# A change to a kernel

A Trainium2 kernel in raw Bass. Each change is traced through the code before it is run; then its result is given, and at the end why.

## The inputs

From the reference program:

~~~python
kernel_name = 'mk_dlrm_tower_d1_rec_r8_1a7abc'
~~~

The reference program's inputs, by name, type and shape:

~~~text
dense_ctx: float32 [512, 16]
ids: int32 [512, 39]
tbl_0: float32 [12500, 16]
tbl_1: float32 [12500, 16]
tbl_2: float32 [1250, 16]
tbl_3: float32 [1250, 16]
tbl_4: float32 [1000, 16]
tbl_5: float32 [1000, 16]
tbl_6: float32 [1250, 16]
tbl_7: float32 [125000, 16]
tbl_8: float32 [12500, 16]
tbl_9: float32 [1250, 16]
tbl_10: float32 [1250, 16]
tbl_11: float32 [1000, 16]
tbl_12: float32 [1250, 16]
tbl_13: float32 [1250, 16]
tbl_14: float32 [125000, 16]
tbl_15: float32 [1000, 16]
tbl_16: float32 [12500, 16]
tbl_17: float32 [1250, 16]
tbl_18: float32 [1250, 16]
tbl_19: float32 [125000, 16]
tbl_20: float32 [125000, 16]
tbl_21: float32 [1250, 16]
tbl_22: float32 [12500, 16]
tbl_23: float32 [12500, 16]
tbl_24: float32 [125000, 16]
tbl_25: float32 [12500, 16]
tbl_26: float32 [12500, 16]
tbl_27: float32 [12500, 16]
tbl_28: float32 [1250, 16]
tbl_29: float32 [125000, 16]
tbl_30: float32 [12500, 16]
tbl_31: float32 [125000, 16]
tbl_32: float32 [1000, 16]
tbl_33: float32 [1000, 16]
tbl_34: float32 [125000, 16]
tbl_35: float32 [1250, 16]
tbl_36: float32 [125000, 16]
tbl_37: float32 [125000, 16]
tbl_38: float32 [12500, 16]
W_top1: float32 [400, 512]
b_top1: float32 [512]
W_top2: float32 [512, 256]
b_top2: float32 [256]
W_top3: float32 [256, 1]
L0_rec_W0: float32 [128, 1521]
L0_rec_b0: float32 [128]
L0_rec_W1: float32 [128, 4992]
L0_rec_b1: float32 [128]
L0_rec_W2: float32 [128, 4992]
L0_rec_b2: float32 [128]
~~~

## The kernel

This version passes the check below.

~~~python
from contextlib import ExitStack
import numpy as np
import concourse.bass as bass
from concourse import mybir
F32 = mybir.dt.float32
F32R = mybir.dt.float32r
I32 = mybir.dt.int32
U32 = mybir.dt.uint32
ALU = mybir.AluOpType
ACT = mybir.ActivationFunctionType
AX = mybir.AxisListType
P = 128
B, F, D, H = 512, 39, 16, 128
FI, FO = 4, -(-F // 4)
FP = FI * FO
F1 = F + 1
CB = P // FI
COLS = CB * D
CHUNKS = B // CB
GB = P // D
GROUPS = CB // GB
R0 = F + 1
K0 = 3 * R0
T0 = (F // 2 + 1 + 2) // 3
SEGMENTS = 4
FT = P // D
XB = 3
TURN_0 = 2
WARM = 3
HID1, HID2, DENSE = 512, 256, 16
XT = 4
W1_PARTS = 3
W2_PARTS = 13
RING = 3
STACK = 32 * 2 + DENSE
C_MASK = 0
C_ID = C_MASK + GB
C_ALL = C_ID + P
JB = 4
OWNERS = "ADADAADADA"
BLOCKS = len(OWNERS)
HALF = BLOCKS // 2
NA, ND = OWNERS.count("A"), OWNERS.count("D")
NA0, ND0 = OWNERS[:HALF].count("A"), OWNERS[:HALF].count("D")
YA, YD = 4, 2
assert NA * GROUPS % YA == 0 and ND * GROUPS % YD == 0 and JB * BLOCKS >= F > JB * (BLOCKS - 1)
CHAINS = 2
STEPS = JB * ND
S_HALF = JB * NA0
S_CHAIN = F - STEPS
S_SUM = S_CHAIN + CHAINS
SLOTS = S_SUM + 1
L0_TILES, L0_PRODS = 4, 2
L0_AFTER = ((0, 3), (0, 8), (1, 3), (1, 8), (2, 3), (2, 8), (3, 1))
L0_AFTER_0 = ((1, 3), (1, 6), (1, 9), (2, 2), (2, 5), (2, 8), (3, 1))
G_AFTER, TURN_1 = 6, (0, 8)
SUM_DIMS, SPLIT_X1 = (2, 0), (3, 0)
DIAG_AFTER = {1: 0, 3: 1, 5: 2, 6: 3}
GATHERS_AFTER = (1, 1, 1, 1, 1, 2, 3)
SPLIT, SPLIT_FROM = tuple(range(T0)), 2
HIGH_AFTER = {0: (3, 4), 1: (0, 0), 2: (0, 5), 3: (1, 0), 4: (1, 5), 5: (2, 0), 6: (2, 5)}
assert sum(GATHERS_AFTER) == FO
def lay_after(prev):
    return (2, 1)
def turn_after(prev):
    return (3, 1)
def segments(i):
    ends = [F - 3 * i + F * u for u in range(SEGMENTS - 1)]
    return [((3 * i + a) % F, a, b) for a, b in zip([0] + ends, ends + [K0])]
def fields_of(q):
    return range(JB * q, min(JB * q + JB, F))
def slot_of(q):
    return JB * OWNERS[:q].count("A")
def uses_before(i, ring, x):
    if i >= ring:
        return T0 * x + i - ring + 1
    return 0 if isinstance(x, int) and x == 0 else T0 * (x - 1) + range(i, T0, ring)[-1] + 1
def splits_before(x, k):
    return len(SPLIT) * (x - SPLIT_FROM) + k
def products_free(x, i):
    if i >= L0_PRODS:
        px, pi = x, i - L0_PRODS
    else:
        px, pi = x - 1, range(i, T0, L0_PRODS)[-1]
    if px >= SPLIT_FROM and pi in SPLIT:
        return "split", splits_before(px, SPLIT.index(pi)) + 1
    return "plain", T0 * px + pi + 1
def halves_free(x, i):
    k = SPLIT.index(i)
    if k >= L0_PRODS:
        return T0 * x + SPLIT[k - L0_PRODS] + 1
    return T0 * (x - 1) + SPLIT[range(k, len(SPLIT), L0_PRODS)[-1]] + 1
def wait_done(engine, semaphore, count):
    if not (isinstance(count, int) and count <= 0):
        engine.wait_ge(semaphore, count)
def build(nc, a):
    ctx = ExitStack()
    with ctx:
        def sb(name, shape, dt=F32):
            return ctx.enter_context(nc.sbuf_tensor(name, shape, dt))
        def ps(name, shape=(P, 512), dt=F32):
            return ctx.enter_context(nc.psum_tensor(name, list(shape), dt))
        def sem(name):
            return ctx.enter_context(nc.semaphore(name))
        const = sb("const", [P, C_ALL])
        rows = sb("rows", [P, CHUNKS, FO], I32)
        first_row = sb("first_row", [P, FO], I32)
        emb = sb("emb", [P, 2, FO * D])
        xt = sb("xt", [P, 2, P])
        x0 = sb("x0", [XB * F, COLS])
        x0t = sb("x0t", [P, XT, GROUPS * F1])
        w0_z = sb("w0_z", [P, T0, H])
        w0 = w0_z[0:K0, :, :]
        w1h = sb("w1h", [P, F * H], F32R)
        w1l = sb("w1l", [P, F * H], F32R)
        w2 = sb("w2", [P, F, H])
        x0a = sb("x0a", [K0, COLS])
        tiles = sb("tiles", [K0, L0_TILES, COLS])
        prod0 = sb("prod0", [K0, L0_PRODS, COLS])
        w0h = sb("w0h", [K0, len(SPLIT), H], F32R)
        w0l = sb("w0l", [K0, len(SPLIT), H], F32R)
        prod0h = sb("prod0h", [K0, L0_PRODS, COLS], F32R)
        prod0l = sb("prod0l", [K0, L0_PRODS, COLS], F32R)
        x1 = sb("x1", [P, COLS])
        x1h = sb("x1h", [P, 2, COLS], F32R)
        x1l = sb("x1l", [P, 2, COLS], F32R)
        prods = sb("prods", [P, H, SLOTS])
        b1 = sb("b1", [P, H])
        chain = sb("chain", [P, CHAINS, H])
        x2t = sb("x2t", [P, 2, H])
        diag = sb("diag", [P, 2, GB, F1])
        gram = sb("gram", [P, F1, B])
        wt3 = sb("wt3", [P, HID2 // P])
        bias = sb("bias", [P, 2])
        bias2d = sb("bias2d", [P, 1])
        bt1 = sb("bt1", [P, HID1 // P])
        bt2 = sb("bt2", [P, HID2 // P])
        z_tiles = B // H
        z = w0_z[:, 0:z_tiles, :].rearrange("p i n -> p (i n)")
        w0ab = gram[0:K0, 0:4, :].rearrange("p j b -> p (j b)")[:, 0:2 * T0 * H].rearrange("p (i n) -> p i n", i=2)
        after = prods[:, :, :].rearrange("p h s -> p (h s)")
        assert SLOTS * H >= 2 * HID1 + HID1 // P * HID2
        wt1 = after[:, 0:2 * HID1].rearrange("p (i n) -> p i n", i=2)
        wt2 = after[:, 2 * HID1:2 * HID1 + HID1 // P * HID2].rearrange("p (i n) -> p i n", i=HID1 // P)
        wt1_0 = x1[:, :]
        wt1d_raw, dense_raw = x0a[0:STACK, :], tiles[0:STACK, 0, :]
        wt1d, dense = prod0h[0:STACK, 0, :], prod0l[0:STACK, 0, :]
        first_split = RING * B // H
        near = F - first_split
        split = near + 2 * COLS // H
        whole = F - split
        def flat(x):
            return x[:, :, :].rearrange("p i n -> p (i n)")
        def w2_halves(i):
            if i < near:
                cols = slice((first_split + i) * H, (first_split + i + 1) * H)
                return w1h[:, cols], w1l[:, cols]
            cols = slice((i - near) * H, (i - near + 1) * H)
            return flat(x1h)[:, cols], flat(x1l)[:, cols]
        def gram_halves(i):
            cols = slice(i % RING * B, (i % RING + 1) * B)
            return w1h[:, cols], w1l[:, cols]
        def w2_pieces():
            rows = w2[:, whole:F, :].rearrange("p j h -> p (j h)")
            return ((rows[:, 0:near * H], w1h[:, first_split * H:], w1l[:, first_split * H:]),
                    (rows[:, near * H:], flat(x1h), flat(x1l)))
        y = prod0[0:1, 0, :]
        h1, h2, z1 = gram[:, 0:4, :], gram[:, 4:6, :], gram[:, 6, :]
        scratch = nc.dram_tensor("x0_rows", (CHUNKS, FP, COLS), F32, kind="Internal").ap()
        acc0, misc = ps("acc0"), ps("misc")
        ya = [ps(f"ya{i}") for i in range(YA)]
        yd = [ps(f"yd{i}") for i in range(YD)]
        ids_in, const_in, w0_in, w2_in = (sem(n) for n in ("ids_in", "const_in", "w0_in", "w2_in"))
        w1_in = [sem(f"w1_in{i}") for i in range(W1_PARTS)]
        zeroed, dense_in, dense_high, dense_ready = (sem(n) for n in ("zeroed", "dense_in", "dense_high", "dense_ready"))
        w2h_ready, w2_split = sem("w2h_ready"), sem("w2_split")
        gram_high, gram_low, l2_done = sem("gram_high"), sem("gram_low"), sem("l2_done")
        bias_in, mlp0_in, mlp_in, out_done = sem("bias_in"), sem("mlp0_in"), sem("mlp_in"), sem("out_done")
        gathered = [sem(f"gathered{i}") for i in range(2)]
        tile_in = [sem(f"tile_in{i}") for i in range(L0_TILES)]
        bias2d_ready = sem("bias2d_ready")
        w0_ready = sem("w0_ready")
        w1h_ready, w1_split = sem("w1h_ready"), sem("w1_split")
        rows_ready = sem("rows_ready")
        ones_ready = sem("ones_ready")
        x0_in = sem("x0_in")
        lay_done, x0_ready = sem("lay_done"), sem("x0_ready")
        scratch_in = sem("scratch_in")
        x0a_in = sem("x0a_in")
        w0h_ready, w0_split = sem("w0h_ready"), sem("w0_split")
        prod0_high, prod0_split = sem("prod0_high"), sem("prod0_split")
        prod0_ready, l0_done = sem("prod0_ready"), sem("l0_done")
        x1_ready = sem("x1_ready")
        x1h_ready, x1_first, x1_split = sem("x1h_ready"), sem("x1_first"), sem("x1_split")
        z_sums, z_adds = sem("z_sums"), sem("z_adds")
        ya_ready, yd_ready = sem("ya_ready"), sem("yd_ready")
        ya_used, yd_used = sem("ya_used"), sem("yd_used")
        sums_done = sem("sums_done")
        x0t_done, x0t_ready = sem("x0t_done"), sem("x0t_ready")
        diag_ready = sem("diag_ready")
        g_done, g_ready = sem("g_done"), sem("g_ready")
        tail_mm, tail_act = sem("tail_mm"), sem("tail_act")
        def chunk_rows(c):
            return scratch[bass.ds(c, 1), :, :].rearrange("c r n -> (c r) n")
        def turned(c):
            return x0t[:, bass.ds(c & (XT - 1), 1), :].rearrange("p c n -> p (c n)")
        w1_raw = w2[:, :, :].rearrange("p j h -> p (j h)")
        def w1_part(i):
            return slice(i * F // W1_PARTS * H, (i + 1) * F // W1_PARTS * H)
        def load_x0a(engine, x):
            for u in range(3):
                engine.dma_start(x0a[u * R0:(u + 1) * R0, :], chunk_rows(x)[0:R0, :]).then_inc(x0a_in, 16)
        def load_tile(engine, x, i):
            wait_done(engine, prod0_ready, uses_before(i, L0_TILES, x))
            for row, a, b in segments(i):
                engine.dma_start(tiles[a:b, i % L0_TILES, :],
                                 chunk_rows(x)[row:row + b - a, :]).then_inc(tile_in[i % L0_TILES], 16)
        def multiply0(engine, x, i):
            if i == 0:
                engine.wait_ge(x0a_in, 3 * 16 * (x + 1))
            slot = i % L0_TILES
            engine.wait_ge(tile_in[slot], 16 * SEGMENTS * (x * len(range(slot, T0, L0_TILES)) + i // L0_TILES + 1))
            kind, count = products_free(x, i)
            wait_done(engine, prod0_split if kind == "split" else l0_done, count)
            engine.tensor_tensor(prod0[:, i % L0_PRODS, :], tiles[:, slot, :], x0a[:, :],
                                 ALU.mult).then_inc(prod0_ready, 1)
        hid, hid2 = (acc0, ya[0], ya[1], ya[2]), (yd[1], ya[3])
        block = ctx.enter_context(nc.Block())
        @block.sync
        def _(sp):
            def store_x0(x):
                sp.wait_ge(x0_ready, x + 1)
                by_row = chunk_rows(x).rearrange("(f o) n -> f (o n)", f=FI)
                for i, cols in enumerate((slice(0, FT * COLS), slice(FT * COLS, FO * COLS))):
                    sp.dma_start(by_row[:, cols].rearrange("f (p b) -> p f b", b=CB),
                                 xt[0:(cols.stop - cols.start) // CB, i, :].rearrange("p (f b) -> p f b", f=FI),
                                 ).then_inc(scratch_in, 16)
            def load_x0(x):
                sp.wait_ge(scratch_in, 2 * 16 * (x + 1))
                wait_done(sp, x0t_done, x)
                for g in range(XB):
                    sp.dma_start(x0[g * F:(g + 1) * F, 0:COLS - g], chunk_rows(x)[0:F, g:COLS]).then_inc(x0_in, 16)
            def load_layer0(x, nxt):
                sp.wait_ge(scratch_in, 2 * 16 * (x + 1))
                wait_done(sp, prod0_ready, T0 * x)
                load_x0a(sp, x)
                for i in range(T0):
                    load_tile(sp, x, i)
                if nxt:
                    store_x0(x + 1)
                    load_x0(x + 1)
            sp.dma_start(rows[:, :, :], a["ids"]).then_inc(ids_in, 16)
            for i in range(W1_PARTS):
                sp.dma_start(w1_raw[:, w1_part(i)], a["w1"].rearrange("p j h -> p (j h)")[:, w1_part(i)]
                             ).then_inc(w1_in[i], 16)
            sp.dma_start(const[:, :], a["const"]).then_inc(const_in, 16)
            sp.dma_start(w0ab, a["w0ab"]).then_inc(w0_in, 16)
            sp.dma_start(b1[:, :], a["b1"].rearrange("(o h) -> o h", o=1).to_broadcast([P, H])
                         ).then_inc(bias_in, 16)
            for i, name in enumerate(("b0", "b2")):
                sp.dma_start(bias[:, i:i + 1], a[name].rearrange("(p o) -> p o", o=1)).then_inc(bias_in, 16)
            store_x0(0)
            sp.wait_ge(scratch_in, 2 * 16)
            load_tile(sp, 0, 0)
            load_tile(sp, 0, 2)
            load_x0(0)
            for i in range(L0_TILES, T0):
                load_tile(sp, 0, i)
            store_x0(1)
            load_x0(1)
            load_layer0(1, True)
            sp.wait_ge(w1_split, W1_PARTS)
            for x in range(2, CHUNKS):
                load_layer0(x, x + 1 < CHUNKS)
                if x - 2 < W2_PARTS:
                    part = slice((x - 2) * F // W2_PARTS, (x - 1) * F // W2_PARTS)
                    sp.dma_start(w2[:, part, :], a["w2"][:, part, :]).then_inc(w2_in, 16)
            sp.dma_start(wt3[:, :], a["w_top3"]).then_inc(mlp_in, 16)
            sp.dma_start(bt1[:, :], a["b_top1"]).then_inc(mlp_in, 16)
            sp.dma_start(bt2[:, :], a["b_top2"]).then_inc(mlp_in, 16)
            sp.wait_ge(zeroed, 2)
            for row in range(0, STACK, 32):
                sp.dma_start(x0a[row:row + DENSE, :], a["W_top1"][3 * H:, :]).then_inc(dense_in, 16)
                sp.dma_start(tiles[row:row + DENSE, 0, :], a["dense_t"]).then_inc(dense_in, 16)
            sp.wait_ge(x1_split, CHUNKS)
            sp.wait_ge(z_sums, CHUNKS)
            sp.dma_start(wt1_0, a["W_top1"][0:H, :]).then_inc(mlp0_in, 16)
            sp.wait_ge(sums_done, 2 * GROUPS * CHUNKS)
            sp.dma_start(wt1, a["W_top1"][H:3 * H, :].rearrange("(i p) n -> p i n", p=P)).then_inc(mlp_in, 16)
            sp.dma_start(wt2, a["W_top2"].rearrange("(i p) n -> p i n", p=P)).then_inc(mlp_in, 16)
            sp.wait_ge(tail_act, 8)
            sp.dma_start(a["out"].rearrange("b o -> o b"), y).then_inc(out_done, 16)
            sp.wait_ge(out_done, 16)
        @block.gpsimd
        def _(pool):
            def gather(c, fo_range):
                wait_done(pool, lay_done, c - 1)
                for fo in fo_range:
                    pool.indirect_dma_start(
                        emb[:, c % 2, fo * D:(fo + 1) * D], None, a["tables"],
                        bass.IndirectOffsetOnAxis(ap=rows[:, c, fo:fo + 1].bitcast(U32), axis=0),
                    ).then_inc(gathered[c % 2], 16)
            def block_diagonal(c, g):
                n = GROUPS * c + g
                pool.wait_ge(x0t_ready, c + 1)
                wait_done(pool, g_done, n - 1)
                row = x0t[:, c % XT, g * F1:(g + 1) * F1].rearrange("p (o j) -> p o j", o=1)
                mask = const[:, C_MASK:C_MASK + GB].rearrange("p (b o) -> p b o", o=1)
                pool.tensor_tensor(diag[:, n % 2, :, :], row.to_broadcast([P, GB, F1]),
                                   mask.to_broadcast([P, GB, F1]), ALU.mult).then_inc(diag_ready, 1)
            def sum_dims_last():
                pool.wait_ge(x1h_ready, CHUNKS)
                terms, count = x1[:, :].rearrange("p (g d b) -> p g d b", g=GROUPS, d=D), D
                while count > 2:
                    count //= 2
                    pool.tensor_tensor(terms[:, :, 0:count, :], terms[:, :, 0:count, :], terms[:, :, count:2 * count, :],
                                       ALU.add).then_inc(z_adds, 1)
                    pool.wait_ge(z_adds, {8: 1, 4: 2, 2: 3}[count])
                out = z[:, (CHUNKS - 1) * CB:].rearrange("p (g b) -> p g b", g=GROUPS)
                pool.tensor_tensor(out, terms[:, :, 0, :], terms[:, :, 1, :], ALU.add).then_inc(z_sums, 1)
            def clear_dense():
                pool.wait_ge(prod0_ready, T0 * CHUNKS)
                pool.memset(wt1d_raw, 0.0).then_inc(zeroed, 1)
                pool.memset(dense_raw, 0.0).then_inc(zeroed, 1)
            def split_dense():
                pool.wait_ge(dense_high, 2)
                pool.wait_ge(diag_ready, GROUPS * (CHUNKS - 1) + 2)
                for i, (raw, halves, row) in enumerate(((x0a[:, :], wt1d, 32), (tiles[:, 0, :], dense, 64))):
                    low = slice(row, row + DENSE)
                    pool.tensor_tensor(halves[low, :], raw[low, :], halves[low, :].bitcast(F32),
                                       ALU.subtract).then_inc(dense_ready, 1)
                    pool.wait_ge(dense_ready, i + 1)
            def split_product(x, i):
                k = SPLIT.index(i)
                pool.wait_ge(prod0_high, splits_before(x, k) + 1)
                pool.wait_ge(prod0_ready, T0 * x + i + 1)
                wait_done(pool, l0_done, halves_free(x, i))
                pool.tensor_tensor(prod0l[:, k % L0_PRODS, :], prod0[:, i % L0_PRODS, :],
                                   prod0h[:, k % L0_PRODS, :].bitcast(F32), ALU.subtract).then_inc(prod0_split, 1)
            pool.wait_ge(ids_in, 2 * 16)
            base = first_row[:, :].rearrange("p (o f) -> p o f", o=1)
            pool.tensor_tensor(rows[:, 0:1, :], rows[:, 0:1, :], base, ALU.add).then_inc(rows_ready, 1)
            pool.wait_ge(rows_ready, 1)
            gather(0, range(FO))
            pool.tensor_tensor(rows[:, 1:, :], rows[:, 1:, :], base.to_broadcast([P, CHUNKS - 1, FO]), ALU.add).then_inc(rows_ready, 1)
            pool.wait_ge(rows_ready, 2)
            gather(1, range(1))
            pool.memset(x0t[:, :, :].rearrange("p c (g j) -> p (c g) j", j=F1)[:, :, F:F1], 1.0).then_inc(ones_ready, 1)
            pool.wait_ge(const_in, 16)
            pool.wait_ge(ones_ready, 1)
            gather(1, range(1, FO))
            gather(2, range(FO))
            for c in range(CHUNKS):
                for i in range(T0):
                    if c + 1 < CHUNKS:
                        multiply0(pool, c + 1, i)
                        if c + 1 >= SPLIT_FROM and i - 1 in SPLIT:
                            split_product(c + 1, i - 1)
                        if c + 1 >= SPLIT_FROM and i == T0 - 1:
                            split_product(c + 1, i)
                    if i in DIAG_AFTER and i < T0 - 1:
                        block_diagonal(c, DIAG_AFTER[i])
                    if c == CHUNKS - 1 and i == 2:
                        sum_dims_last()
                    if c == CHUNKS - 1 and i == 3:
                        split_dense()
                    if c + 3 < CHUNKS:
                        gather(c + 3, range(sum(GATHERS_AFTER[:i]), sum(GATHERS_AFTER[:i + 1])))
                    if i == T0 - 1:
                        block_diagonal(c, DIAG_AFTER[i])
                if c == CHUNKS - 2:
                    clear_dense()
        @block.tensor
        def _(pe):
            def lay_out(c):
                pe.wait_ge(gathered[c % 2], 16 * FO * (c // 2 + 1))
                pe.transpose(misc[:, 0:P], emb[:, c % 2, 0:P], const[:, C_ID:C_ID + P])
                pe.transpose(misc[0:FO * D - P, P:2 * P], emb[:, c % 2, P:FO * D], const[:, C_ID:C_ID + P]
                             ).then_inc(lay_done, 1)
            def turn_x0(c):
                pe.wait_ge(x0_in, 16 * XB * (c + 1))
                by_group = x0[:, :].rearrange("p (n g) -> p g n", g=GROUPS)
                pe.transpose(misc[:, 0:XB * F], by_group[:, 0, :], const[0:XB * F, C_ID:C_ID + XB * F])
                pe.transpose(misc[:, XB * F:GROUPS * F], by_group[0:F, XB, :], const[0:F, C_ID:C_ID + F]
                             ).then_inc(x0t_done, 1)
            def layer0(x, i):
                first, last = i == 0, i == T0 - 1
                if first:
                    wait_done(pe, x1_ready, x)
                if x >= SPLIT_FROM and i in SPLIT:
                    k = SPLIT.index(i)
                    high, low = prod0h[:, k % L0_PRODS, :], prod0l[:, k % L0_PRODS, :]
                    pe.wait_ge(prod0_split, splits_before(x, k) + 1)
                    pe.matmul(acc0[:, :], w0h[:, k, :], high, start=first, stop=False)
                    pe.matmul(acc0[:, :], w0l[:, k, :], high, start=False, stop=False)
                    pe.matmul(acc0[:, :], w0h[:, k, :], low, start=False, stop=last).then_inc(l0_done, 1)
                else:
                    pe.wait_ge(prod0_ready, T0 * x + i + 1)
                    pe.matmul(acc0[:, :], w0[:, i, :], prod0[:, i % L0_PRODS, :],
                              start=first, stop=last).then_inc(l0_done, 1)
            def gram_group(n, g):
                pe.wait_ge(sums_done, 2 * n + 2)
                pe.wait_ge(diag_ready, n + 1)
                wait_done(pe, g_ready, n)
                pe.matmul(misc[:, 0:GB * F1], x2t[:, g % 2, :],
                          diag[:, g % 2, :, :].rearrange("p b j -> p (b j)"),
                          start=True, stop=True).then_inc(g_done, 1)
            def layer1_block(c, g, q):
                n = GROUPS * c + g
                k = OWNERS[:q].count(OWNERS[q])
                if OWNERS[q] == "A":
                    out, ready = ya[(NA * g + k) % YA], ya_ready
                    wait_done(pe, ya_used, NA * n + k - YA + 1)
                else:
                    out, ready = yd[(ND * g + k) % YD], yd_ready
                    wait_done(pe, yd_used, JB * (ND * n + k - YD + 1))
                fields = fields_of(q)
                cols = slice(fields[0] * H, (fields[-1] + 1) * H)
                xs, out = slice(g * P, (g + 1) * P), out[:, 0:len(fields) * H]
                pe.matmul(out, x1h[:, c % 2, xs], w1h[:, cols], start=True, stop=False)
                pe.matmul(out, x1h[:, c % 2, xs], w1l[:, cols], start=False, stop=False)
                pe.matmul(out, x1l[:, c % 2, xs], w1h[:, cols], start=False, stop=True).then_inc(ready, 1)
            def chunk(c, prev, nxt, lay):
                l0_after = L0_AFTER if prev else L0_AFTER_0
                for g in range(GROUPS):
                    if g == 0 and not prev:
                        pe.wait_ge(x1_first, 1)
                    if g == (0 if prev else 1):
                        pe.wait_ge(x1_split, c + 1)
                    for q in range(BLOCKS):
                        layer1_block(c, g, q)
                        if nxt and (g, q) in l0_after:
                            layer0(c + 1, l0_after.index((g, q)))
                        if not prev and (g, q) == TURN_1:
                            pe.wait_ge(x0_ready, 2)
                            turn_x0(1)
                        if lay and (g, q) == lay_after(prev):
                            pe.wait_ge(x0t_ready, c + 2)
                            wait_done(pe, g_ready, GROUPS * c + g - 1)
                            lay_out(c + 2)
                        if lay and (g, q) == turn_after(prev):
                            pe.wait_ge(x0_ready, c + 3)
                            wait_done(pe, g_ready, GROUPS * c + g - 1)
                            turn_x0(c + 2)
                        if q == G_AFTER and (g or prev):
                            if not prev and g == 1:
                                pe.wait_ge(x0t_ready, 2)
                            if lay and g == lay_after(prev)[0]:
                                pe.wait_ge(x0_ready, c + 3)
                            if lay and g == turn_after(prev)[0]:
                                pe.wait_ge(x0t_ready, c + 3)
                            gram_group(GROUPS * c + g - 1, (g - 1) % GROUPS)
            pe.wait_ge(const_in, 16)
            lay_out(0)
            pe.wait_ge(x0_ready, 1)
            pe.wait_ge(w0_ready, 1)
            pe.wait_ge(w1_in[0], 16)
            pe.wait_ge(scratch_in, 2 * 16)
            for _ in range(WARM):
                pe.matmul(ya[YA - 1][:, :], const[:, C_ID:C_ID + P], w1_raw[:, 0:COLS], start=True, stop=True)
            for i in range(T0):
                layer0(0, i)
                if i == TURN_0:
                    turn_x0(0)
            pe.wait_ge(x0t_ready, 1)
            lay_out(1)
            pe.wait_ge(w1_split, W1_PARTS)
            chunk(0, False, True, True)
            pe.wait_ge(w0_split, 1)
            for c in range(1, CHUNKS - 2):
                chunk(c, True, True, True)
            chunk(CHUNKS - 2, True, True, False)
            chunk(CHUNKS - 1, True, False, False)
            def hidden1_early(m):
                pe.matmul(hid[m][:, :], wt1_0[:, m * P:(m + 1) * P], z[:, :], start=True, stop=False)
            pe.wait_ge(mlp0_in, 16)
            pe.wait_ge(z_sums, CHUNKS)
            hidden1_early(0)
            pe.wait_ge(ya_used, NA * GROUPS * CHUNKS - 2)
            hidden1_early(1)
            pe.wait_ge(ya_used, NA * GROUPS * CHUNKS)
            hidden1_early(2)
            hidden1_early(3)
            pe.wait_ge(dense_ready, 2)
            for m, out in enumerate(hid):
                pe.matmul(out[:, :], wt1d[:, m * P:(m + 1) * P], dense, start=False, stop=False)
            gram_group(GROUPS * CHUNKS - 1, GROUPS - 1)
            l2 = yd[0]
            pe.wait_ge(w2_in, 16 * W2_PARTS)
            pe.wait_ge(g_ready, GROUPS * CHUNKS)
            for j in range(whole):
                pe.matmul(l2[:, :], w2[:, j, :], gram[:, j, :], start=(j == 0), stop=False)
            for i in range(split):
                (wh, wl), (gh, gl) = w2_halves(i), gram_halves(i)
                pe.wait_ge(w2h_ready, 1 + (i >= near))
                pe.wait_ge(gram_high, i + 1)
                pe.matmul(l2[:, :], wh, gh, start=False, stop=False)
                pe.wait_ge(w2_split, 1 + (i >= near))
                pe.matmul(l2[:, :], wl, gh, start=False, stop=False)
                pe.wait_ge(gram_low, i + 1)
                pe.matmul(l2[:, :], wh, gl, start=False, stop=(i == split - 1)).then_inc(l2_done, 1)
            pe.wait_ge(mlp_in, 5 * 16)
            for m, out in enumerate(hid):
                pe.matmul(out[:, :], wt1[:, 0, m * P:(m + 1) * P], gram[:, F, :], start=False, stop=False)
            pe.wait_ge(tail_act, 1)
            for m, out in enumerate(hid):
                pe.matmul(out[:, :], wt1[:, 1, m * P:(m + 1) * P], z1,
                          start=False, stop=True).then_inc(tail_mm, 1)
            for m, out in enumerate(hid2):
                for i in range(HID1 // P):
                    pe.wait_ge(tail_act, 2 + i)
                    mm = pe.matmul(out[:, :], wt2[:, i, m * P:(m + 1) * P], h1[:, i, :],
                                   start=(i == 0), stop=(i == HID1 // P - 1))
                mm.then_inc(tail_mm, 1)
            for i in range(HID2 // P):
                pe.wait_ge(tail_act, 6 + i)
                mm = pe.matmul(l2[0:1, :], wt3[:, i:i + 1], h2[:, i, :],
                               start=(i == 0), stop=(i == HID2 // P - 1))
            mm.then_inc(tail_mm, 1)
        @block.vector
        def _(dve):
            def multiply_add(c, g, q):
                n, k = GROUPS * c + g, OWNERS[:q].count("D")
                dve.wait_ge(yd_ready, ND * n + k + 1)
                for i, j in enumerate(fields_of(q)):
                    step = JB * k + i
                    wait_done(dve, yd_used, STEPS * n + step - CHAINS + 1)
                    product = yd[(ND * g + k) % YD][:, i * H:(i + 1) * H]
                    x = turned(c)[:, g * F1 + j:g * F1 + j + 1]
                    run = chain[:, step % CHAINS, :]
                    if step == STEPS - CHAINS:
                        wait_done(dve, sums_done, 2 * n)
                    out = run if step < STEPS - CHAINS else prods[:, :, S_CHAIN + step % CHAINS]
                    if step == 1:
                        dve.tensor_scalar(out, product, x, None, ALU.mult).then_inc(yd_used, 1)
                    else:
                        dve.scalar_tensor_tensor(out, product, x, run if step else b1[:, :],
                                                 ALU.mult, ALU.add).then_inc(yd_used, 1)
            def sum_half(c, g, half):
                n = GROUPS * c + g
                dve.wait_ge(ya_used, NA * n + (NA if half else NA0))
                if half:
                    dve.wait_ge(yd_used, STEPS * (n + 1))
                    dve.wait_ge(sums_done, 2 * n + 1)
                    wait_done(dve, g_done, n - 1)
                    src, out = prods[:, :, S_HALF:SLOTS], x2t[:, g % 2, :]
                else:
                    wait_done(dve, sums_done, 2 * n)
                    src, out = prods[:, :, 0:S_HALF], prods[:, :, S_SUM]
                dve.tensor_reduce(out, src, AX.X, ALU.add).then_inc(sums_done, 1)
            def halves(x, c):
                return x[:, bass.ds(c & 1, 1), :].rearrange("p c (g n) -> p (c g) n", n=P)
            def split_x1(c):
                dve.wait_ge(x1h_ready, c + 1)
                dve.scalar_tensor_tensor(halves(x1l, c), acc0[:, :].rearrange("p (n g) -> p g n", g=GROUPS), bias[:, 0:1],
                                         halves(x1h, c).bitcast(F32), ALU.add, ALU.subtract).then_inc(x1_split, 1)
            def sum_dims(c):
                if isinstance(c, int) and c == 0:
                    dve.wait_ge(l0_done, T0 + z_tiles)
                dve.tensor_reduce(z[:, bass.ds(c * CB, CB)].rearrange("p (g b) -> p g b", g=GROUPS),
                                  x1[:, :].rearrange("p (g d b) -> p g b d", g=GROUPS, d=D), AX.X,
                                  ALU.add).then_inc(z_sums, 1)
            def chunk(c, prev, nxt):
                for g in range(GROUPS):
                    for half in range(2):
                        own = [q for q in range(half * HALF, (half + 1) * HALF) if OWNERS[q] == "D"]
                        for q in own:
                            multiply_add(c, g, q)
                            if q != own[0]:
                                if nxt and (g, half) == SUM_DIMS:
                                    sum_dims(c)
                                if nxt and (g, half) == SPLIT_X1:
                                    split_x1(c + 1)
                                continue
                            if half:
                                sum_half(c, g, 0)
                            elif g:
                                sum_half(c, g - 1, 1)
                            elif prev:
                                sum_half(c - 1, GROUPS - 1, 1)
            dve.wait_ge(lay_done, 1)
            dve.wait_ge(w0_in, 16)
            dve.tensor_tensor(w0[:, :, :].rearrange("p s h -> p (s h)"), w0ab[:, 0], w0ab[:, 1],
                              ALU.add).then_inc(w0_ready, 1)
            for i in range(W1_PARTS):
                dve.wait_ge(w1h_ready, i + 1)
                dve.tensor_tensor(w1l[:, w1_part(i)], w1_raw[:, w1_part(i)], w1h[:, w1_part(i)].bitcast(F32),
                                  ALU.subtract).then_inc(w1_split, 1)
            for i in range(T0):
                multiply0(dve, 0, i)
            dve.wait_ge(bias_in, 3 * 16)
            dve.wait_ge(x1h_ready, 1)
            by_group = acc0[:, :].rearrange("p (n g) -> p g n", g=GROUPS)
            for groups, done in ((slice(0, 1), x1_first), (slice(1, GROUPS), x1_split)):
                cols = slice(groups.start * P, groups.stop * P)
                dve.scalar_tensor_tensor(x1l[:, 0, cols].rearrange("p (g n) -> p g n", n=P), by_group[:, groups, :], bias[:, 0:1],
                                         x1h[:, 0, cols].rearrange("p (g n) -> p g n", n=P).bitcast(F32),
                                         ALU.add, ALU.subtract).then_inc(done, 1)
            dve.wait_ge(w0h_ready, 1)
            dve.tensor_tensor(w0l[:, :, :], w0[:, SPLIT[0]:SPLIT[-1] + 1, :], w0h[:, :, :].bitcast(F32),
                              ALU.subtract).then_inc(w0_split, 1)
            chunk(0, False, True)
            with dve.Fori(1, CHUNKS - 1) as c:
                chunk(c, True, True)
            chunk(CHUNKS - 1, True, False)
            sum_half(CHUNKS - 1, GROUPS - 1, 1)
            for i, (raw, high, low) in enumerate(w2_pieces()):
                dve.wait_ge(w2h_ready, i + 1)
                dve.tensor_tensor(low, raw, high.bitcast(F32), ALU.subtract).then_inc(w2_split, 1)
            for i in range(split):
                high, low = gram_halves(i)
                dve.wait_ge(gram_high, i + 1)
                wait_done(dve, l2_done, i - RING + 1)
                dve.tensor_tensor(low, gram[:, whole + i, :], high.bitcast(F32), ALU.subtract).then_inc(gram_low, 1)
        @block.scalar
        def _(act):
            def evacuate_layout(c):
                act.wait_ge(lay_done, c + 1)
                wait_done(act, scratch_in, 2 * 16 * c)
                act.activation(xt[:, 0, :], misc[:, 0:P], ACT.Copy)
                act.activation(xt[0:FO * D - P, 1, :], misc[0:FO * D - P, P:2 * P], ACT.Copy).then_inc(x0_ready, 1)
            def evacuate_x0t(c):
                act.wait_ge(x0t_done, c + 1)
                act.activation(turned(c).rearrange("p (g j) -> p g j", j=F1)[:, :, 0:F],
                               misc[:, 0:GROUPS * F].rearrange("p (g j) -> p g j", j=F),
                               ACT.Copy).then_inc(x0t_ready, 1)
            def evacuate_x1(c):
                act.wait_ge(l0_done, T0 * (c + 1))
                wait_done(act, z_sums, c)
                act.activation(x1[:, :].rearrange("p (g n) -> p g n", g=GROUPS),
                               acc0[:, :].rearrange("p (n g) -> p g n", g=GROUPS), ACT.Identity, bias=bias[:, 0:1]).then_inc(x1_ready, 1)
                act.wait_ge(x1_ready, c + 1)
                act.activation(x1h[:, bass.ds(c & 1, 1), :].rearrange("p c n -> p (c n)"), x1[:, :],
                               ACT.Copy).then_inc(x1h_ready, 1)
            def evacuate_gram(n):
                act.wait_ge(g_done, n + 1)
                act.activation(gram[:, :, bass.ds(n * GB, GB)],
                               misc[:, 0:GB * F1].rearrange("p (b j) -> p j b", b=GB),
                               ACT.Copy).then_inc(g_ready, 1)
            def multiply(c, g, q):
                n, k = GROUPS * c + g, OWNERS[:q].count("A")
                act.wait_ge(ya_ready, NA * n + k + 1)
                if k in (0, NA0):
                    wait_done(act, sums_done, 2 * n + (1 if k else 0) - 1)
                for i, j in enumerate(fields_of(q)):
                    mm = act.activation(prods[:, :, slot_of(q) + i], ya[(NA * g + k) % YA][:, i * H:(i + 1) * H], ACT.Copy,
                                        scale=turned(c)[:, g * F1 + j:g * F1 + j + 1])
                mm.then_inc(ya_used, 1)
            def round_product(x, i):
                k = SPLIT.index(i)
                act.wait_ge(prod0_ready, T0 * x + i + 1)
                wait_done(act, l0_done, halves_free(x, i))
                act.activation(prod0h[:, k % L0_PRODS, :], prod0[:, i % L0_PRODS, :], ACT.Copy).then_inc(prod0_high, 1)
            def chunk(c, prev, nxt, lay):
                for g in range(GROUPS):
                    for q in range(BLOCKS):
                        if OWNERS[q] == "A":
                            multiply(c, g, q)
                        for i in SPLIT:
                            if (g, q) == HIGH_AFTER[i] and (lay if i == 0 else prev and nxt):
                                round_product(c + 1 + (i == 0), i)
                        if lay and (g, q - 2) == lay_after(prev):
                            evacuate_layout(c + 2)
                        if lay and (g, q - 2) == turn_after(prev):
                            evacuate_x0t(c + 2)
                        if not prev and (g, q) == (TURN_1[0], TURN_1[1] + 1):
                            evacuate_x0t(1)
                        if not nxt and (g, q) == (1, 2):
                            act.wait_ge(dense_in, 6 * 16)
                            act.wait_ge(l0_done, T0 * CHUNKS)
                            act.activation(wt1d, wt1d_raw, ACT.Copy).then_inc(dense_high, 1)
                            act.activation(dense, dense_raw, ACT.Copy).then_inc(dense_high, 1)
                        if q == G_AFTER + 1 and (g or prev):
                            evacuate_gram(GROUPS * c + g - 1)
                        if nxt and (g, q) == (L0_AFTER[-1][0], L0_AFTER[-1][1] - 1):
                            evacuate_x1(c + 1)
            act.dma_start(first_row[:, :], a["first_row"]).then_inc(ids_in, 16)
            for i in range(W1_PARTS):
                act.wait_ge(w1_in[i], 16)
                act.activation(w1h[:, w1_part(i)], w1_raw[:, w1_part(i)], ACT.Copy).then_inc(w1h_ready, 1)
            evacuate_layout(0)
            act.wait_ge(scratch_in, 2 * 16)
            load_x0a(act, 0)
            for i in range(1, L0_TILES, 2):
                load_tile(act, 0, i)
            evacuate_x0t(0)
            act.wait_ge(bias_in, 3 * 16)
            act.mul(bias2d[:, :], bias[:, 1:2], float(D)).then_inc(bias2d_ready, 1)
            act.wait_ge(w0_ready, 1)
            act.activation(w0h[:, :, :], w0[:, SPLIT[0]:SPLIT[-1] + 1, :], ACT.Copy).then_inc(w0h_ready, 1)
            act.wait_ge(l0_done, T0)
            act.activation(x1h[:, 0, :].rearrange("p (g n) -> p g n", g=GROUPS), acc0[:, :].rearrange("p (n g) -> p g n", g=GROUPS),
                           ACT.Identity, bias=bias[:, 0:1]).then_inc(x1h_ready, 1)
            evacuate_layout(1)
            act.wait_ge(x1_split, 1)
            act.activation(x1[:, :].rearrange("p (g n) -> p g n", g=GROUPS), acc0[:, :].rearrange("p (n g) -> p g n", g=GROUPS),
                           ACT.Identity, bias=bias[:, 0:1]).then_inc(x1_ready, 1)
            chunk(0, False, True, True)
            with act.Fori(1, CHUNKS - 2) as c:
                chunk(c, True, True, True)
            chunk(CHUNKS - 2, True, True, False)
            chunk(CHUNKS - 1, True, False, False)
            act.wait_ge(w2_in, 16 * W2_PARTS)
            for raw, high, _ in w2_pieces():
                act.activation(high, raw, ACT.Copy).then_inc(w2h_ready, 1)
            evacuate_gram(GROUPS * CHUNKS - 1)
            act.wait_ge(g_ready, GROUPS * CHUNKS)
            for i in range(split):
                wait_done(act, l2_done, i - RING + 1)
                act.activation(gram_halves(i)[0], gram[:, whole + i, :], ACT.Copy).then_inc(gram_high, 1)
            act.wait_ge(l2_done, split)
            act.wait_ge(bias2d_ready, 1)
            act.activation(z1, yd[0][:, :], ACT.Identity, bias=bias2d[:, 0:1]).then_inc(tail_act, 1)
            act.wait_ge(mlp_in, 5 * 16)
            for m, src in enumerate(hid):
                act.wait_ge(tail_mm, 1 + m)
                act.activation(h1[:, m, :], src[:, :], ACT.Relu, bias=bt1[:, m:m + 1]).then_inc(tail_act, 1)
            for m, src in enumerate(hid2):
                act.wait_ge(tail_mm, 5 + m)
                act.activation(h2[:, m, :], src[:, :], ACT.Relu, bias=bt2[:, m:m + 1]).then_inc(tail_act, 1)
            act.wait_ge(tail_mm, 7)
            act.activation(y, yd[0][0:1, :], ACT.Copy).then_inc(tail_act, 1)
def constants():
    pack = np.zeros((P, C_ALL), np.float32)
    for row in range(P):
        pack[row, C_MASK + row % GB] = 1.0
        pack[row, C_ID + row] = 1.0
    return pack
def layer0_layout(w):
    w = w.reshape(H, F, F)
    pair = np.zeros((K0, 2, T0, H), np.float32)
    i = np.arange(F)
    for tile in range(T0):
        for u in range(3):
            shift = 3 * tile + u
            if shift > F // 2:
                continue
            pair[R0 * u:R0 * u + F, 0, tile] = w[:, i, (i + shift) % F].T
            if shift:
                pair[R0 * u:R0 * u + F, 1, tile] = w[:, (i + shift) % F, i].T
    return pair.reshape(K0, 2, T0 * H)
def kernel(**inputs):
    import concourse.bacc as bacc
    from concourse.bass_utils import run_bass_kernel_spmd
    def host(name):
        return np.ascontiguousarray(np.asarray(inputs[name]))
    tables = [host(f"tbl_{f}") for f in range(F)]
    starts = np.cumsum([0] + [len(t) for t in tables])
    field = np.minimum(np.arange(FP), F - 1).reshape(FI, FO).T
    arrays = {
        "tables": np.concatenate(tables),
        "ids": host("ids").reshape(CHUNKS, GROUPS, GB, F).transpose(0, 2, 1, 3).reshape(CHUNKS, CB, F)[:, :, field].transpose(3, 1, 0, 2).reshape(P, CHUNKS, FO),
        "first_row": np.repeat(starts[field.T].astype(np.int32), CB, axis=0),
        "const": constants(),
        "w0ab": layer0_layout(host("L0_rec_W0")),
        "w1": host("L0_rec_W1").reshape(H, F, H).transpose(2, 1, 0),
        "w2": host("L0_rec_W2").reshape(H, F, H).transpose(2, 1, 0),
        "b0": host("L0_rec_b0"), "b1": host("L0_rec_b1"), "b2": host("L0_rec_b2"),
        "W_top1": host("W_top1"), "W_top2": host("W_top2"),
        "dense_t": host("dense_ctx").T,
        "w_top3": host("W_top3").reshape(HID2 // P, P).T,
        "b_top1": host("b_top1").reshape(HID1 // P, P).T,
        "b_top2": host("b_top2").reshape(HID2 // P, P).T,
    }
    nc = bacc.Bacc("TRN2", target_bir_lowering=False, num_devices=1)
    aps = {}
    for name in arrays:
        arrays[name] = np.ascontiguousarray(arrays[name])
        aps[name] = nc.dram_tensor(f"in_{name}", arrays[name].shape, mybir.dt.from_np(arrays[name].dtype),
                                   kind="ExternalInput").ap()
    aps["out"] = nc.dram_tensor("out_y", (B, 1), F32, kind="ExternalOutput").ap()
    build(nc, aps)
    r = run_bass_kernel_spmd(nc, [{f"in_{n}": v for n, v in arrays.items()}], core_ids=[0])
    return r.results[0]["out_y"]
~~~

## The check

Each version is built for the chip and then run in the instruction-level simulator with its race detector on. The run must end, and the outputs must be finite and agree with the reference within bounds. A version can fail by a data race, a semaphore race, a deadlock, NaN or inf, wrong values, a read of memory that it has not written, or a refusal by the build. The simulator fills memory that was never written with NaN and refuses most reads of bytes that still belong to an earlier tile.

## Change 1, to the kernel above

~~~diff
--- before.py
+++ after.py
@@ -195,7 +195,7 @@
         z_sums, z_adds = sem("z_sums"), sem("z_adds")
         ya_ready, yd_ready = sem("ya_ready"), sem("yd_ready")
         ya_used, yd_used = sem("ya_used"), sem("yd_used")
-        sums_done = sem("sums_done")
+        sums_done, folded = sem("sums_done"), sem("folded")
         x0t_done, x0t_ready = sem("x0t_done"), sem("x0t_ready")
         diag_ready = sem("diag_ready")
         g_done, g_ready = sem("g_done"), sem("g_ready")
@@ -308,6 +308,11 @@
                 mask = const[:, C_MASK:C_MASK + GB].rearrange("p (b o) -> p b o", o=1)
                 pool.tensor_tensor(diag[:, n % 2, :, :], row.to_broadcast([P, GB, F1]),
                                    mask.to_broadcast([P, GB, F1]), ALU.mult).then_inc(diag_ready, 1)
+            def fold_products(g, half):
+                n, first = GROUPS * (CHUNKS - 1) + g, S_HALF if half else 0
+                pool.wait_ge(ya_used, NA * n + first // JB + 2)
+                into = prods[:, :, first + JB:first + 2 * JB]
+                pool.tensor_tensor(into, prods[:, :, first:first + JB], into, ALU.add).then_inc(folded, 1)
             def sum_dims_last():
                 pool.wait_ge(x1h_ready, CHUNKS)
                 terms, count = x1[:, :].rearrange("p (g d b) -> p g d b", g=GROUPS, d=D), D
@@ -325,6 +330,7 @@
             def split_dense():
                 pool.wait_ge(dense_high, 2)
                 pool.wait_ge(diag_ready, GROUPS * (CHUNKS - 1) + 2)
+                pool.wait_ge(folded, 2)
                 for i, (raw, halves, row) in enumerate(((x0a[:, :], wt1d, 32), (tiles[:, 0, :], dense, 64))):
                     low = slice(row, row + DENSE)
                     pool.tensor_tensor(halves[low, :], raw[low, :], halves[low, :].bitcast(F32),
@@ -350,26 +356,35 @@
             pool.wait_ge(ones_ready, 1)
             gather(1, range(1, FO))
             gather(2, range(FO))
-            for c in range(CHUNKS):
+            for c in range(CHUNKS - 1):
                 for i in range(T0):
-                    if c + 1 < CHUNKS:
-                        multiply0(pool, c + 1, i)
-                        if c + 1 >= SPLIT_FROM and i - 1 in SPLIT:
-                            split_product(c + 1, i - 1)
-                        if c + 1 >= SPLIT_FROM and i == T0 - 1:
-                            split_product(c + 1, i)
+                    multiply0(pool, c + 1, i)
+                    if c + 1 >= SPLIT_FROM and i - 1 in SPLIT:
+                        split_product(c + 1, i - 1)
+                    if c + 1 >= SPLIT_FROM and i == T0 - 1:
+                        split_product(c + 1, i)
                     if i in DIAG_AFTER and i < T0 - 1:
                         block_diagonal(c, DIAG_AFTER[i])
-                    if c == CHUNKS - 1 and i == 2:
-                        sum_dims_last()
-                    if c == CHUNKS - 1 and i == 3:
-                        split_dense()
                     if c + 3 < CHUNKS:
                         gather(c + 3, range(sum(GATHERS_AFTER[:i]), sum(GATHERS_AFTER[:i + 1])))
                     if i == T0 - 1:
                         block_diagonal(c, DIAG_AFTER[i])
-                if c == CHUNKS - 2:
-                    clear_dense()
+            clear_dense()
+            last = CHUNKS - 1
+            block_diagonal(last, 0)
+            sum_dims_last()
+            fold_products(0, 0)
+            block_diagonal(last, 1)
+            fold_products(0, 1)
+            split_dense()
+            fold_products(1, 0)
+            block_diagonal(last, 2)
+            fold_products(1, 1)
+            fold_products(2, 0)
+            block_diagonal(last, 3)
+            fold_products(2, 1)
+            fold_products(3, 0)
+            fold_products(3, 1)
         @block.tensor
         def _(pe):
             def lay_out(c):
@@ -537,16 +552,19 @@
                         dve.scalar_tensor_tensor(out, product, x, run if step else b1[:, :],
                                                  ALU.mult, ALU.add).then_inc(yd_used, 1)
             def sum_half(c, g, half):
-                n = GROUPS * c + g
+                n, first = GROUPS * c + g, S_HALF if half else 0
                 dve.wait_ge(ya_used, NA * n + (NA if half else NA0))
+                if isinstance(c, int) and c == CHUNKS - 1:
+                    dve.wait_ge(folded, 2 * g + half + 1)
+                    first += JB
                 if half:
                     dve.wait_ge(yd_used, STEPS * (n + 1))
                     dve.wait_ge(sums_done, 2 * n + 1)
                     wait_done(dve, g_done, n - 1)
-                    src, out = prods[:, :, S_HALF:SLOTS], x2t[:, g % 2, :]
+                    src, out = prods[:, :, first:SLOTS], x2t[:, g % 2, :]
                 else:
                     wait_done(dve, sums_done, 2 * n)
-                    src, out = prods[:, :, 0:S_HALF], prods[:, :, S_SUM]
+                    src, out = prods[:, :, first:S_HALF], prods[:, :, S_SUM]
                 dve.tensor_reduce(out, src, AX.X, ALU.add).then_inc(sums_done, 1)
             def halves(x, c):
                 return x[:, bass.ds(c & 1, 1), :].rearrange("p c (g n) -> p (c g) n", n=P)
~~~

### Trace

1. The diff, hunk by hunk.
 - Semaphores: `folded` is added.
 - Pool: new `fold_products`, which reads and writes `prods`, waits on `ya_used` and increments `folded`.
 - `split_dense` gains `pool.wait_ge(folded, 2)`.
 - Pool main loop: it stops at chunk 14. Chunk 15 is written out with eight folds placed among the diagonals, `sum_dims_last` and `split_dense`.
 - DVE `sum_half`: in chunk 15 it waits on `folded` and starts its reduction JB slots later.

2. Constants. CB = 32, CHUNKS = 16, GROUPS = 4, T0 = 7. A owns blocks 0, 2, 4, 5, 7, 9, so NA = 6 and NA0 = 3; D owns 1, 3, 6, 8, so STEPS = 16. S_HALF = 12, S_CHAIN = 23, S_SUM = 25, SLOTS = 26. `slot_of` gives block 0 slots 0–3, block 2 slots 4–7, block 4 slots 8–11, block 5 slots 12–15, block 7 slots 16–19 and block 9 slots 20–22 (three fields).

3. Does the fold touch full, written blocks? Half 0: `first` = 0, and slots 0:4 are added into 4:8 after `ya_used >= 6n + 2`, that is, blocks 0 and 2. Half 1: `first` = 12, 12 // 4 = 3, and slots 12:16 are added into 16:20 after `6n + 5`, that is, blocks 5 and 7. `mm.then_inc(ya_used, 1)` sits on each block's last activation, and ScalarE's queue is strict FIFO. The short block 9 is in neither fold. For n = 60 the waits are 362 and 365; for n = 63 they are 380 and 383.

4. Does the sum stay complete? Half 0 reads 4:12, which holds blocks 0+2 and block 4, and writes slot 25. Half 1 reads 16:26: blocks 5+7, block 9, the chains in 23 and 24, and the half sum in 25. Every term is counted once. Only the fp32 addition order differs.

5. Do the `folded` counts agree? The folds are issued (0,0), (0,1), (1,0), (1,1), (2,0), (2,1), (3,0), (3,1), giving 1 to 8. DVE waits `2 * g + half + 1`, the same number. The call `sum_half(c - 1, GROUPS - 1, 1)` in chunk 15 has c = 14 and takes neither the wait nor the offset, correctly, as no fold ran for it. Inside `Fori`, c is not an int, so the old form holds. The final `sum_half(15, 3, 1)` waits for 8. Only Pool increments `folded`.

6. Can a count arrive out of order? Folds (1,1) and (2,0) are neighbours on Pool without a wait on `folded` between them. An instruction completes only when all eight cores are done, and the Trainium skill describes each core as taking instructions in its queue order, so a later instruction cannot complete on all cores before the earlier one. Each core handles its own 16 partitions, and the two folds use disjoint slots, 12:20 and 0:8. No fold reads another partition's bytes.

7. May ScalarE overwrite slots 0–7 for the next group while Pool still folds? `multiply` at k = 0 of group n+1 waits `sums_done >= 2(n+1) - 1` = 2n+1, which is half 0 of n, and that sum waited for its fold. At k = 3 it waits 2n+2, which is half 1, whose sum waited for the second fold. The chain fold → `folded` → reduction → `sums_done` → ScalarE → `ya_used` → next fold also orders fold (0,0) against (1,0). For n = 60, ScalarE's k = 0 waits 119 and k = 3 waits 120, so chunk 14's last sums are finished before those slots are rewritten.

8. Are there other users of `prods`? DVE writes chain slots 23, 24 and slot 25 while Pool works on 0–7 or 12–19; these are different elements of interleaved rows. ScalarE writing block 4 (8–11) or block 9 (20–22) beside a fold is likewise disjoint. The tail's `wt1` and `wt2` DMAs overwrite `prods` after `sums_done >= 128`, which follows `folded >= 8`.

9. Deadlock at the start of chunk 15? `block_diagonal(15, 0)` needs `g_done >= 59`. `sum_dims_last` needs `x1h_ready >= 16`, which ScalarE gives in chunk 14. Fold (0,0) needs 362, and ScalarE's k = 0 there needs `sums_done` 119, from chunk 14. Diagonal 61 needs `g_done >= 60`: gram 59 at PE (0, 6), which needs 120 sums and no fold. Fold (0,1) needs 365, whose k = 3 gate is 120 sums. DVE's `sum_half(15, 0, 0)` needs `folded` 1, and that fold asks nothing of this sum.

10. Deadlock around `split_dense`? It waits `diag_ready >= 62` and `folded >= 2`, both already issued on Pool ahead of it, and `dense_high >= 2`. ScalarE gives the latter at (1, 2), after blocks 0 and 2 of group 61; block 0 needs 121 sums, hence `folded >= 1` only. Its `dense_in` comes from sync after `zeroed`, which `clear_dense` raises before the folds. Sync's earlier waits concern loads already consumed by then. DVE's `sum_half(15, 0, 1)` needs `folded` 2, available before `split_dense`. No cycle.

11. The later groups.
 - Fold (1,0) needs 368, reached by (1, 2).
 - Diagonal 62 needs gram 60, which needs 122 sums and `folded` 2.
 - Fold (1,1) needs 371, whose k = 3 needs 122 sums.
 - Fold (2,0) needs 374, gated by 123 sums and `folded` 3.
 - Diagonal 63 needs gram 61, which needs 124 sums and `folded` 4; fold (1,1) stands before it.
 - Fold (2,1) needs 377, gated by 124 sums.
 - Fold (3,0) needs 380, gated by 125 sums and `folded` 5.
 - Fold (3,1) needs 383, gated by 126 sums and `folded` 6.

 Each requirement points to an earlier Pool instruction. Gram 63 in the tail needs `diag_ready` 64 and `sums_done` 128, both reached.

12. What did the removed loop carry? For c = 15 only four diagonals, `sum_dims_last` and `split_dense`; multiplies and gathers were off. All six remain in the same relative order, each with its waits. `clear_dense` still follows chunk 14's work. The guard `c + 1 < CHUNKS` is always true for c ≤ 14.

13. Legality. The fold is an fp32 SBUF `tensor_tensor` add on GpSimd with 128 partitions and shape [128, 128, 4]; input and output coincide exactly, element for element. No PSUM is involved. One more semaphore is taken, and no memory is added. The tuple assignments to `n, first` parse with the conditional on `first` only.

14. Weighing: no fault remains. The riskiest access is Pool's in-place write to `prods` slots 4:8 and 16:20 between ScalarE's writes and DVE's reduction; `dve.wait_ge(folded, 2 * g + half + 1)` closes its far side and the `ya_used` wait its near side. The forecast is that the version passes.

Verdict before the run: it passes the check (chance of passing: 92 in 100).

### Result

The version passed the check. It also gave the right result on a Trainium2 chip.

## Why change 1 passed

A near version failed with a data race:

~~~text
RaceCondition: Serialization hazard (Pool instruction with Q7 core 2 reading SBUF partitions 32-47 then Pool instruction with Q7 core 0 reading SBUF partitions 32-47): the earlier instruction is Pool instruction #441 and engine Pool is only synchronized with Pool instructions through #440 when the current instruction issues; two Q7 cores both reading, or both writing, the same 16 SBUF partitions at the same time can corrupt data and hang the Pool engine (seen on trn2 hardware). Make the Pool engine wait for the earlier instruction's completion before it issues the current one.
Earlier instruction:
[cut]
~~~

From that version to this one:

~~~diff
--- before.py
+++ after.py
@@ -331,4 +331,5 @@
                 pool.wait_ge(dense_high, 2)
                 pool.wait_ge(diag_ready, GROUPS * (CHUNKS - 1) + 2)
+                pool.wait_ge(folded, 2)
                 for i, (raw, halves, row) in enumerate(((x0a[:, :], wt1d, 32), (tiles[:, 0, :], dense, 64))):
                     low = slice(row, row + DENSE)
~~~

The weakest place is on Pool, between `fold_products(0, 1)` and `split_dense()`. The message decides the rule: two Q7 cores both reading, or both writing, the same 16 partitions at once can corrupt data and hang Pool. Cores are counted from the operand's start partition. The skill page adds that consecutive Pool instructions are no barrier between cores.

A fold covers partitions from 0, so core 2 serves 32–47. The first subtraction in `split_dense` uses `row` 32 with DENSE = 16, so core 0 serves 32–47. That is the pairing in the message. The message's instruction text is cut, but the `diag_ready` wait covers Pool through `block_diagonal(last, 1)`, and the only Pool compute instruction between that one and the subtraction is `fold_products(0, 1)`, so it is #441.

The near version lacks only `pool.wait_ge(folded, 2)`. Its remaining waits do not cover the fold: `diag_ready` 62 is raised by `block_diagonal(last, 1)`, issued before it, and `dense_high` comes from ScalarE at (1, 2), which has waited for 121 sums and so only for `folded` 1, the first fold. In the kernel before the change that diagonal stood directly ahead of `split_dense`, so the `diag_ready` wait was enough. The second fold makes `folded` 2, so the added line holds the subtraction until it completes. On the far side, `pool.wait_ge(dense_ready, i + 1)` finishes each subtraction before the next Pool instruction.

The trace in hindsight. The outcome was forecast on sound data-flow steps: 7 orders `prods`, and 9 to 11 find no cycle. The deciding hazard was not reached. Step 10 cites `folded >= 2` only as a wait that cannot deadlock, not as the barrier between differently started Pool operands. Step 6 treats cores for folds alone, all starting at partition 0, and never compares them with the operands at rows 32 and 64. Step 14 names the `prods` write as the riskiest access and so misses this one.

The pass settles the doubts about deadlock and the `prods` reuse; the chip run also gave the right result.

To carry over. When a Pool instruction is inserted before another Pool instruction whose operand starts at a different partition, work out which Q7 core serves each 16 partitions in both. Check that a wait or an explicit drain that covers the inserted instruction's completion stands between them, since a wait on an earlier Pool instruction does not cover it.
